# Grid embedding, graph convolutions, scanned token mixing and a rank-masked MLP

A Trainium2 kernel in raw Bass, and a series of changes to it. Each change is traced through the code, then its result is given.

The kernel embeds sixteen images in eight pairs, with one image of a pair on partitions 0 to 63 and the other on 64 to 127. It builds an adjacency matrix from one-hot edges and runs three graph convolutions on it. Four token mixers follow, each a convolution plus a chunked scan, and then an MLP masked by a radix selection. The five engines run separate instruction streams, and only hand-counted semaphores order them. SBUF regions are reused under several names: `XS` holds `XIN`, `AGG`, `HID` and `YT`, and `XTB` holds the one-hot tiles, `DIAG`, `XT` and `GEL`. During embedding the tensor engine transposes into PSUM banks 0 to 2, the Scalar and Vector engines copy into `XT`, and matmuls accumulate into banks 4 and 5 in turn.

## The inputs

The reference program's inputs, by name, type and shape:

~~~text
x: float32 [16, 3, 224, 224]
L0_tok_W_embed: float32 [192, 64]
L0_tok_b_embed: float32 [64]
L0_tok_W_gcn: float32 [3, 64, 64]
L0_tok_b_gcn: float32 [3, 64]
L0_tok_W_out: float32 [64, 64]
L0_tok_b_out: float32 [64]
L0_tok_edge_index: int32 [2, 3024]
L0_attn_Win: float32 [64, 64]
L0_attn_bin_: float32 [64]
L0_attn_Wout: float32 [64, 64]
L0_attn_bout: float32 [64]
L0_attn_A: float32 [4, 64, 64]
L0_attn_Bm: float32 [4, 64, 64]
L0_attn_Cm: float32 [4, 64, 64]
L0_attn_Dm: float32 [4, 64, 64]
L0_ffn_attention_mask: float32 [8, 1, 1, 1024]
L0_ffn_wr: float32 [64, 1]
L0_ffn_br: float32 [1]
L0_ffn_w1: float32 [64, 256]
L0_ffn_b1: float32 [256]
L0_ffn_w2: float32 [256, 64]
L0_ffn_b2: float32 [64]
~~~

## The kernel

This version passes the check below. Parts that the changes do not touch are left out, as marked.

~~~python
from contextlib import ExitStack
import concourse.bass as bass
from concourse import mybir
F32 = mybir.dt.float32
BF16 = mybir.dt.bfloat16
I32 = mybir.dt.int32
ALU = mybir.AluOpType
ACT = mybir.ActivationFunctionType
AX = mybir.AxisListType
NB = 16
NP = NB // 2
HP = NP // 2
GRID = 28
N = GRID * GRID
TT = 112
NT = N // TT
HN = N // 2
CH = 64
LC = 28
NCH = N // LC
NG = 3
NL = 4
NE = 4 * GRID * (GRID - 1)
EC = 28
EP = NE // EC
ZW = LC + CH
QB = CH + 1
LEVELS = 5
SWC = LEVELS * CH + LC + CH
KK = N // 2 - 1
UNITS = 2 * NT
EPS = 1e-5
RADIX = [29, 26, 23, 20, 17, 14, 11, 8, 5, 2, 0]
def tower(nc, x, w_embed, b_embed, w_gcn, b_gcn, w_tok, b_tok, edges, w_in, b_in, w_out, b_out,
          A, B, C, D, wr, br, w1, b1, w2, b2, c_ident, c_sel, c_tri, c_sum, c_pos, c_digit, out):
    ctx = ExitStack()
    with ctx:
        def sb(name, shape, dt=F32):
            return ctx.enter_context(nc.sbuf_tensor(name, shape, dt))
        def sem(name):
            return ctx.enter_context(nc.semaphore(name))
        PS = ctx.enter_context(nc.psum_tensor("PS", [128, 8, 512], F32))
        UC = sb("UC", [128, NP, N])
        UCF = UC[:, :, :].rearrange("p g n -> p (g n)")
        BIG = sb("BIG", [128, 2 * NT * NB * CH])
        T = BIG[0:TT, 0:NT * NB * CH].rearrange("p (k b c) -> p k b c", k=NT, b=NB)
        RES = BIG[0:TT, NT * NB * CH:].rearrange("p (k b c) -> p k b c", k=NT, b=NB)
        HW = BIG[0:TT, 0:NT * NB * CH].rearrange("p (k g m) -> p k g m", k=NT, g=NP)
        Q0 = 2 * NT * NB * CH - NL * (LC + 1) * QB
        Q = BIG[0:CH, Q0:].rearrange("p (l q c) -> p l q c", l=NL, q=LC + 1)
        XS = sb("XS", [128, 2 * 2 * 1792])
        XIN = XS[0:84, :].rearrange("p (s w) -> p s w", s=2)
        XP = BIG[0:84, 0:7168].rearrange("p (s g q) -> p s g q", s=2, g=GRID)
        HID = XS[:, 0:8 * N].rearrange("p (s c n) -> p s c n", s=2, c=4)
        XTB = sb("XTB", [128, 2 * 3 * HN])
        XT = XTB[:, :].rearrange("p (s c g i) -> p s c g i", s=2, c=3, g=14)
        ONE = XTB[:, :].bitcast(BF16)
        EYEW = ONE[0:TT, 0:2 * N]
        OSRC = ONE[0:EP, 2 * N:4 * N].rearrange("p (s n) -> p s n", s=2)
        ODST = ONE[0:EP, 4 * N:4 * N + 2 * HN].rearrange("p (s n) -> p s n", s=2)
        GEL = XTB[0:TT, 0:1024].rearrange("p (s c) -> p s c", s=2)
        CM = sb("CM", [128, NT * N])
        ADJ = CM[0:TT, :].rearrange("p (k n) -> p k n", k=NT)
        RW = CM[:, 0:2 * LC * ZW].rearrange("p (a q z) -> p a q z", a=2, q=LC)
        R = sb("R", [128, NL, LC, QB])
        SWA = sb("SWA", [128, NL, SWC])
        SWS = sb("SWS", [128, LEVELS, 128])
        SW = sb("SW", [128, 2, LC + CH])
        POS = sb("POS", [128, N])
        IOTA = sb("IOTA", [128, N])
        IDENT = sb("IDENT", [128, 128])
        II = sb("II", [64, 128])
        SELF = sb("SELF", [24, 512], BF16)
        TRI = sb("TRI", [TT, 2 * TT], BF16)
        SUMM = sb("SUMM", [128, 129])
        DIG = sb("DIG", [128, len(RADIX)], I32)
        ONES = sb("ONES", [128, 129])
        WE = sb("WE", [128, 3, 128])
        WG = sb("WG", [128, NG, 128])
        WL = sb("WL", [128, 3, 128])
        RF = R[:, :, :, :].rearrange("p l q c -> p (l q c)")
        W1 = RF[:, 0:512].rearrange("p (q m) -> p q m", q=4)
        W2 = RF[:, 512:1024].rearrange("p (q m) -> p q m", q=4)
        WR = RF[:, 1024:2048].rearrange("p (g m) -> p g m", g=NP)
        BIAS = sb("BIAS", [128, 10])
        BROW = sb("BROW", [TT, 4, CH])
        U2 = UC[0:64, :, :].rearrange("p g n -> p (g n)")
        PAR = U2[:, 0:2048].rearrange("p (l m c) -> p l m c", l=NL, m=4)
        WIO = U2[:, 2048:2304].rearrange("p (m c) -> p m c", m=2)
        PN = U2[:, 2304:2816].rearrange("p (t l c) -> p t l c", t=2, l=NL)
        PNN = U2[:, 2816:3328].rearrange("p (l c) -> p l c", l=NL)
        EI = sb("EI", [EP, 2, EC], I32)
        EF = sb("EF", [EP, 2, EC])
        DG = sb("DG", [TT, 4, NT])
        DIAG = XTB[0:TT, 0:N].rearrange("p (k t) -> p k t", k=NT)
        DROW = sb("DROW", [128, N])
        AGG = XS[:, 0:2 * N].rearrange("p (s n) -> p s n", s=2)
        ST = POS[0:TT, 0:672].rearrange("p (h u s) -> p h u s", h=2, s=6)
        LNS = sb("LNS", [TT, 5, 56])
        MEAN = sb("MEAN", [TT, 2, 56])
        RSTD = sb("RSTD", [TT, 2, 56])
        ES = sb("ES", [TT, 128])
        SC = sb("SC", [128, 2, HP, LC + 1])
        SX = sb("SX", [128, HP, LC])
        ZF = sb("ZF", [TT, 3, 56])
        ZB = sb("ZB", [TT, 3, 56], BF16)
        Z3 = sb("Z3", [24, 2, N], BF16)
        WROW = CM[:, 0:N]
        JUNK = CM[:, N:2 * N]
        GTR = CM[0:NB, 2 * N:3 * N]
        EQR = CM[0:NB, 3 * N:4 * N]
        KEY = sb("KEY", [128, 4], I32)
        CNT = sb("CNT", [128, 2])
        PREF = sb("PREF", [128, 2], I32)
        WTOK = sb("WTOK", [TT, NT, NB])
        GEB = sb("GEB", [TT, 2, NT, NB], BF16)
        GSUM = sb("GSUM", [TT, NB])
        GSB = sb("GSB", [TT, NB], BF16)
        WM = sb("WM", [TT, NT, NB])
        YT = XS[0:TT, 8 * N:8 * N + 512]
        SF = IOTA[0:24, 0:512]
        par_in = sem("par_in")
        wts_in = sem("wts_in")
        mlp_in = sem("mlp_in")
        zeroed = sem("zeroed")
        edge_in = sem("edge_in")
        x_in = [sem("x_in0"), sem("x_in1")]
        x_perm = sem("x_perm")
        pre_mm = sem("pre_mm")
        pre_ev = sem("pre_ev")
# ... lines 131 to 171 left out
        y_mm = sem("y_mm")
        y_ev = sem("y_ev")
        stored = sem("stored")
        block = ctx.enter_context(nc.Block())
        prep = []
        def product(mms, copies, after):
            prep.append((mms, copies, after))
            return len(prep) - 1
        def bank(i):
            return PS[:, i % 8, :]
        def build_prep():
            p = len(prep)
            b = bank(p)
            last = product([(b[0:64, l:l + 1], PAR[:, l, 2, 0:64], ONES[0:64, 128:129]) for l in range(NL)],
                           [(Q[:, l, 0, 64:65], b[0:64, l:l + 1]) for l in range(NL)], -1)
            b = bank(len(prep))
            product([(b[:, 64 * j:64 * j + 64], WIO[:, j, :], IDENT[0:64, 0:64]) for j in range(2)],
                    [(WL[64 * a:64 * a + 64, 1 + j, 64 * a:64 * a + 64], b[64 * a:64 * a + 64, 64 * j:64 * j + 64])
                     for j in range(2) for a in range(2)], -1)
            b = bank(len(prep))
            product([(b[:, 64 * l:64 * l + 64], PAR[:, l, 3, :], IDENT[0:64, 0:64]) for l in range(NL)],
                    [(SWA[:, :, LEVELS * CH + LC:SWC], b[:, 0:256].rearrange("p (l c) -> p l c", l=NL))], -1)
            power = [PAR[:, l, 0, 0:64] for l in range(NL)]
            m = 1
            while m < LC + 1:
                w = min(m, LC + 1 - m)
                for l in range(NL):
                    for q in range(0, w, 7):
                        n = min(7, w - q)
                        b = bank(len(prep))
                        o = b[0:64, 0:n * QB].rearrange("p (q c) -> p q c", q=n)
                        step = product([(o, power[l], Q[:, l, q:q + n, :])],
                                       [(Q[:, l, m + q:m + q + n, :], o)], last)
                if 2 * m < LC + 1:
                    b = bank(len(prep))
                    turn = (m.bit_length()) % 2
                    step = product([(b[0:64, 64 * l:64 * l + 64], Q[:, l, m, 0:64], power[l]) for l in range(NL)],
                                   [(PN[:, turn, :, :], b[0:64, 0:256].rearrange("p (l c) -> p l c", l=NL))], step)
                    power = [PN[:, turn, l, :] for l in range(NL)]
                last = step
                m *= 2
            for l in range(NL):
                for q in range(0, LC, 7):
                    b = bank(len(prep))
                    o = b[:, 0:7 * QB].rearrange("p (q c) -> p q c", q=7)
                    product([(o, PAR[:, l, 1, :], Q[:, l, q:q + 7, :])], [(R[:, l, q:q + 7, :], o)], last)
            b = bank(len(prep))
            product([(b[:, LC * l:LC * l + LC], II[:, :], Q[:, l, 0:LC, 64]) for l in range(NL)],
                    [(SWA[:, :, LEVELS * CH:LEVELS * CH + LC], b[:, 0:NL * LC].rearrange("p (l c) -> p l c", l=NL))], last)
            b = bank(len(prep))
            last = product([(b[0:64, 128 * l:128 * l + 128], Q[:, l, LC, 0:64], II[:, :]) for l in range(NL)],
                           [(PNN[:, :, :], b[0:64, :].rearrange("p (l c) -> p l c", l=NL))], last)
            b = bank(len(prep))
            last = product([(b[:, 64 * l:64 * l + 64], II[:, :], Q[:, l, LC, 0:64]) for l in range(NL)],
                           [(SWA[:, :, 0:64], b[:, 0:256].rearrange("p (l c) -> p l c", l=NL))], last)
            for r in range(1, LEVELS):
                b = bank(len(prep))
                nxt = product([(b[:, 64 * l:64 * l + 64], PNN[:, l, :], SWA[0:64, l, 64 * r - 64:64 * r]) for l in range(NL)],
                              [(SWA[:, :, 64 * r:64 * r + 64], b[:, 0:256].rearrange("p (l c) -> p l c", l=NL))], last)
                if r < LEVELS - 1:
                    b = bank(len(prep))
                    last = product([(b[0:64, 128 * l:128 * l + 128], SWA[0:64, l, 64 * r - 64:64 * r], PNN[:, l, :]) for l in range(NL)],
                                   [(PNN[:, :, :], b[0:64, :].rearrange("p (l c) -> p l c", l=NL))], nxt)
                else:
                    last = nxt
        build_prep()
        NPREP = len(prep)
# ... lines 239 to 248 left out
        for a in range(2):
            s = slice(64 * a, 64 * a + 64)
            loads += [
                (BIAS[s, 0:1], b_embed.unsqueeze(1)), (BIAS[s, 1:4], b_gcn.rearrange("l c -> c l")),
                (BIAS[s, 4:8], b1.rearrange("(q c) -> c q", c=64)),
                (WE[s, :, s], w_embed.rearrange("(c q) m -> q c m", c=3)),
                (WG[s, :, s], w_gcn.rearrange("l c m -> c l m")),
                (WL[s, 0, s], w_tok),
            ]
        sel_f = SF
        tri_f = IOTA[0:TT, 512:512 + 2 * TT]
        @block.sync
        def _(sp):
            for l in range(NL):
                sp.dma_start(PAR[:, l, 0, 0:64], A[l]).then_inc(par_in, 16)
                sp.dma_start(PAR[:, l, 1, 0:64], B[l]).then_inc(par_in, 16)
                sp.dma_start(PAR[:, l, 1, 64:128], B[l]).then_inc(par_in, 16)
                sp.dma_start(PAR[:, l, 2, 0:64], C[l]).then_inc(par_in, 16)
                sp.dma_start(PAR[:, l, 3, 0:64], D[l]).then_inc(par_in, 16)
                sp.dma_start(PAR[:, l, 3, 64:128], D[l]).then_inc(par_in, 16)
                sp.dma_start(Q[:, l, 0, 0:64], c_ident[0:64, 0:64]).then_inc(par_in, 16)
            sp.dma_start(EI[:, :, :], edges.rearrange("s (p j) -> p s j", p=EP)).then_inc(edge_in, 16)
            sp.dma_start(sel_f[0:24, :], c_sel).then_inc(edge_in, 16)
            sp.dma_start(tri_f[:, 0:TT], c_tri).then_inc(edge_in, 16)
            for i in range(2):
                for a in range(2):
                    sp.dma_start(XIN[:, i, a * 1792:a * 1792 + 1792], x_v[2 * i + a]).then_inc(x_in[i], 16)
            sp.wait_ge(zeroed, 1)
            for dst, src in loads:
                sp.dma_start(dst, src, allow_slow_non_contiguous=True).then_inc(wts_in, 16)
            for g in range(2, NP):
                sp.wait_ge(x_perm, g - 1)
                for a in range(2):
                    sp.dma_start(XIN[:, g % 2, a * 1792:a * 1792 + 1792], x_v[2 * g + a]).then_inc(x_in[g % 2], 16)
            for l in range(NL):
                for h in range(2):
                    sp.wait_ge(z_split, 2 * l + h + 1)
                    if l > 0:
                        sp.wait_ge(tok_mm, (1 + l) * UNITS + (h + 1) * NT)
                    for part in range(3):
                        for a in range(2):
                            dst = Z3[8 * part + a:8 * part + 8:2, h, :].rearrange("g (c j) -> g c j", j=LC)
                            sp.dma_start(dst, ZB[:, part, LC * a:LC * a + LC]).then_inc(z_in, 16)
            sp.wait_ge(zeroed, 3)
            for a in range(2):
                s = slice(64 * a, 64 * a + 64)
                sp.dma_start(W1[s, :, s], w1.rearrange("c (q m) -> c q m", m=64)).then_inc(mlp_in, 16)
                sp.dma_start(W2[s, :, s], w2.rearrange("(q c) m -> c q m", c=64)).then_inc(mlp_in, 16)
                for g in range(NP):
                    sp.dma_start(WR[s, g, 2 * g + a:128:16], wr.broadcast_to([64, 8]),
                                 allow_slow_non_contiguous=True).then_inc(mlp_in, 16)
            for g in range(NP):
                sp.wait_ge(y_ev, 2 * g + 2)
                for a in range(2):
                    sp.dma_start(out_v[:, :, 2 * g + a, :], T[:, :, 2 * g + a, :]).then_inc(stored, 16)
            sp.wait_ge(stored, 16 * NB)
        NLOADS = len(loads)
        NMLP = NB + 4
        def unit(k, h):
            return k, slice(8 * h, 8 * h + 8)
        @block.tensor
        def _(pe):
            mm = nc.tensor.matmul
            SXF = SX[:, :, :].rearrange("p g c -> p (g c)")
            pe.wait_ge(par_in, 16 * 7 * NL)
            pe.wait_ge(wts_in, 16 * NLOADS)
            pe.wait_ge(zeroed, 2)
            for n, (mms, _, after) in enumerate(prep):
                need = max(after, n - 8)
# ... lines 318 to 324 left out
            for s in range(2):
# ... lines 326 to 332 left out
                with nc.tensor.Fori(0, EC // 2) as c:
                    for j in range(2):
                        pe.wait_ge(hot, c * 2 + (s * EC + j + 1))
                        for k in range(NT):
                            last = mm(PS[0:TT, k, 0:HN], OSRC[:, j, TT * k:TT * k + TT], ODST[:, j, :],
                                      start=False, stop=True, skip_group_check=True)
                        last.then_inc(hot_mm, 1)
            pe.wait_ge(adj_ev, 2 * NT)
            for k in range(NT):
                for j in range(NT):
                    last = mm(PS[0:TT, 0, k:k + 1], ADJ[:, j, TT * k:TT * k + TT], ONES[0:TT, 0:1],
                              start=(j == 0), stop=(j == NT - 1))
            last.then_inc(deg_mm, 1)
            pe.wait_ge(eye_set, 4)
            for k in range(NT):
                last = mm(PS[:, 1 + k // 4, TT * (k % 4):TT * (k % 4) + TT], ONES[0:TT, 0:128], DIAG[:, k, :],
                          start=True, stop=True)
                if k == 0:
                    last.then_inc(emb_mm, 2)
            last.then_inc(deg_mm, 1)
            pe.wait_ge(eye_set, 5)
            def embed_pair(i, s):
                pe.wait_ge(x_perm, i * 2 + s + 1)
                for half in range(2):
                    for q in range(3):
                        for t in range(5 if q < 2 else 4):
                            col = 14 * half + 5 * q + t
                            last = nc.tensor.transpose(PS[:, q, 84 * t:84 * t + 84], XP[:, s, col, :], IDENT[0:84, 0:84])
                        last.then_inc(emb_t, 1)
                    pe.wait_ge(emb_tv, i * 8 + 4 * s + 2 * half + 2)
                    pe.wait_ge(emb_tw, i * 4 + 2 * s + half + 1)
                    e = 2 * s + half
                    pe.wait_ge(emb_ev, i * 4 + (e + 1))
                    for c in range(3):
                        last = mm(PS[:, 4 + e % 2, 0:HN], WE[:, c, :], XT[:, half, c, :, :],
                                  start=(c == 0), stop=(c == 2))
                    last.then_inc(emb_mm, 1)
            with nc.tensor.Fori(0, NP // 2) as i:
                embed_pair(i, 0)
                embed_pair(i, 1)
            for l in range(NG):
                for h in range(2):
                    if l == 0:
                        pe.wait_ge(emb_ev, 2 * NP + 2)
                    else:
                        pe.wait_ge(h_ready, (l - 1) * NP + HP * (h + 1))
                    for k in range(NT):
                        n = l * UNITS + h * NT + k
                        if n >= 2:
                            pe.wait_ge(hw_ev, n - 1)
                        for g in range(HP):
                            last = mm(PS[0:TT, n % 2, 128 * g:128 * g + 128], UC[:, HP * h + g, TT * k:TT * k + TT],
                                      WG[:, l, :], start=True, stop=True)
                        last.then_inc(hw_mm, 1)
                for g in range(NP):
                    n = l * NP + g
                    pe.wait_ge(hw_ev, l * UNITS + (g // HP + 1) * NT)
                    if n >= 2:
# ... lines 391 to 396 left out
            def tok_stage(s, w, ready):
                for h in range(2):
                    for k in range(NT):
                        n = s * UNITS + h * NT + k
                        ready(h, k)
                        if n >= 2:
                            pe.wait_ge(tok_ev, n - 1)
                        for g in range(HP):
                            last = mm(PS[0:TT, n % 2, 128 * g:128 * g + 128], UC[:, HP * h + g, TT * k:TT * k + TT],
                                      w, start=True, stop=True)
                        last.then_inc(tok_mm, 1)
            def transposes(r, h):
                for k in range(NT):
# ... lines 410 to 419 left out
                    last.then_inc(tp_mm, 1)
            tok_stage(0, WL[:, 0, :], lambda h, k: pe.wait_ge(h_ready, (NG - 1) * NP + HP * (h + 1)))
            for h in range(2):
                transposes(0, h)
# ... lines 424 to 426 left out
            def mixer_half(l, h):
                pe.wait_ge(uc_ready, (l + 1) * UNITS + (h + 1) * NT)
                pe.wait_ge(staged, l + 1)
                if not isinstance(l, int) or l > 0:
                    pe.wait_ge(z_ev, 2 * l + h - 1)
# ... lines 432 to 479 left out
            def radix(r):
                pe.wait_ge(cnt_rd, r + 1)
                mm(PS[:, 6, 0:1], SUMM[:, 0:128], CNT[:, 1:2], start=True, stop=True).then_inc(rad_mm, 1)
            def mlp_pair(g):
                for q in range(4):
# ... lines 485 to 490 left out
                for s in range(2):
                    n = 2 * g + s
                    pe.wait_ge(f_ev, 8 * g + 8)
                    if n >= 2:
                        pe.wait_ge(y_ev, n - 1)
                    for k in range(4 * s, min(4 * s + 4, NT)):
                        for q in range(4):
# ... lines 498 to 511 left out
            for k in range(NT - 1):
                mm(o[:, k + 1:NT, :], TRI[:, TT:2 * TT],
                   GEB[:, 1, k:k + 1, :].broadcast_to([TT, NT - 1 - k, NB]), start=False, stop=True, skip_group_check=True)
            mm(o, TRI[:, TT:2 * TT], GSB[:, :].unsqueeze(1).broadcast_to([TT, NT, NB]), start=False, stop=True,
               skip_group_check=True).then_inc(msk_mm, 1)
            for g in range(NP):
                mlp_pair(g)
        @block.scalar
        def _(act):
            with nc.scalar.Fori(0, NP // 2) as i:
                for s in range(2):
                    for half in range(2):
                        act.wait_ge(emb_mm, i * 4 + (2 * s + half + 1))
                        for q in (0, 2):
                            act.wait_ge(emb_t, i * 12 + 6 * s + 3 * half + q + 1)
                            n = 5 if q < 2 else 4
                            dst = XT[:, half, :, 5 * q:5 * q + n, :]
                            src = PS[:, q, 0:84 * n].rearrange("p (g c i) -> p c g i", g=n, c=3)
                            nc.scalar.copy(dst, src).then_inc(emb_tv, 1)
            for l in range(NG):
                for g in range(NP):
                    n = l * NP + g
                    act.wait_ge(agg_sc, n + 1)
                    nc.scalar.activation(UC[:, g, :], AGG[:, n % 2, :], ACT.Relu,
                                         bias=BIAS[:, 1 + l:2 + l]).then_inc(h_ready, 1)
            def to_uc(r, h):
                for k in range(NT):
                    n = r * UNITS + h * NT + k
                    act.wait_ge(tp_mm, n + 1)
                    nc.scalar.copy(UC[:, HP * h:HP * h + HP, TT * k:TT * k + TT],
                                   PS[:, 2 + (h * NT + k) % 2, 0:HP * TT].rearrange("p (g t) -> p g t", g=HP))\
                        .then_inc(uc_ready, 1)
# ... lines 544 to 546 left out
            def mixer_half(l, h):
                act.wait_ge(conv_mm, 2 * l + h + 1)
                if not isinstance(l, int) or l > 0 or h > 0:
                    act.wait_ge(scan_mm, 6 * (2 * l + h))
                nc.scalar.copy(ES[:, :].rearrange("p (a c) -> p a c", a=2),
                               PS[0:TT, 4 + h, 0:2 * ZW].rearrange("p (a z) -> p a z", a=2)[:, :, LC:ZW]).then_inc(es_ev, 1)
                m0 = 6 * (2 * l + h)
                for r in range(6):
                    act.wait_ge(scan_mm, m0 + r + 1)
                    if r < 2:
                        act.wait_ge(zeroed, 2)
                        if not isinstance(l, int) or l > 0 or h > 0:
                            act.wait_ge(z_mm, 2 * l + h)
                    src = PS[:, 6 + r % 2, 0:TT].rearrange("p (g c) -> p g c", g=HP)
                    if r < LEVELS:
                        nc.scalar.copy(SC[:, r % 2, :, 1:LC + 1], src).then_inc(scan_ev, 1)
                    else:
                        nc.scalar.copy(SX[:, :, 1:LC], src[:, :, 0:LC - 1]).then_inc(scan_ev, 1)
                act.wait_ge(z_mm, 2 * l + h + 1)
                if not isinstance(l, int) or l > 0 or h > 0:
                    act.wait_ge(z_split, 2 * l + h)
                nc.scalar.copy(ZF[:, 0, :].rearrange("p (a j) -> p a j", a=2),
                               PS[0:TT, 4 + h, 0:2 * ZW].rearrange("p (a z) -> p a z", a=2)[:, :, 0:LC]).then_inc(z_ev, 1)
                for k in range(NT):
                    n = (2 + l) * UNITS + h * NT + k
                    u = l * UNITS + h * NT + k
                    act.wait_ge(tok_mm, n + 1)
                    if not isinstance(l, int) or u >= 2:
                        act.wait_ge(gel_used, u - 1)
                    nc.scalar.activation(GEL[:, (h * NT + k) % 2, :], PS[0:TT, (h * NT + k) % 2, :], ACT.Gelu).then_inc(tok_ev, 1)
            for l in range(NL):
# ... lines 578 to 585 left out
            for g in range(NP):
                if g >= 2:
                    act.wait_ge(y_mm, 2 * g - 2)
                for q in range(4):
                    for s in range(2):
                        n = 8 * g + 2 * q + s
                        act.wait_ge(f_mm, n + 1)
                        nc.scalar.activation(HID[:, g % 2, q, HN * s:HN * s + HN], PS[:, n % 2, 0:HN],
                                             ACT.Gelu_apprx_tanh, bias=BIAS[:, 4 + q:5 + q]).then_inc(f_ev, 1)
        @block.gpsimd
        def _(pool):
            chain = [0]
            def link(ins):
                chain[0] += 1
                ins.then_inc(pool_ch, 1)
                pool.wait_ge(pool_ch, chain[0])
            g_ = nc.gpsimd
            for buf in (WE, WG, WL):
                link(g_.memset(buf[:], 0.0))
            g_.memset(ONES[:, 0:128], 1.0)
            link(g_.memset(BIAS[:, :], 0.0))
            g_.memset(ONES[:, 128:129], 1.0 / CH).then_inc(zeroed, 1)
            g_.memset(SW[:, :, :], 0.0)
            g_.memset(SWS[:, :, :], 0.0)
            g_.memset(SX[:, :, :], 0.0)
            g_.memset(SC[:, :, :, :], 0.0).then_inc(zeroed, 1)
            link(g_.memset(EYEW[:, :], 0.0))
            link(g_.affine_select(out=EYEW[:, :], in_=EYEW[:, :], compare_op=ALU.not_equal, fill=1.0, base=N,
                             pattern=[[-1, 2 * N]], channel_multiplier=1))
            pool.wait_ge(edge_in, 48)
            link(g_.tensor_copy(SELF[:, :], sel_f[0:24, :]))
            link(g_.tensor_copy(TRI[:, 0:TT], tri_f[:, 0:TT]))
            link(g_.memset(TRI[:, TT:2 * TT], 1.0))
            link(g_.iota(IOTA[:, :], pattern=[[1, N]], base=0, channel_multiplier=0,
                         allow_small_or_imprecise_dtypes=True))
            g_.memset(GSUM[:, :], 0.0).then_inc(eye_set, 2)
            for g in range(NP):
                pool.wait_ge(x_in[g % 2], 32 * (g // 2 + 1))
                if g == 0:
                    pool.wait_ge(pre_ev, NPREP)
                    pool.wait_ge(pre_mm, NPREP)
                if g >= 2:
                    pool.wait_ge(emb_t, 6 * (g - 1))
                g_.tensor_copy(XP[:, g % 2, :, :].rearrange("p g (a j) -> p g a j", a=16),
                               XIN[:, g % 2, :].rearrange("p (a g j) -> p g a j", a=16, g=GRID)).then_inc(x_perm, 1)
            def stage(l):
                for a in range(2):
                    s = slice(64 * a, 64 * a + 64)
                    g_.tensor_copy(SWS[s, :, s], SWA[s, l, 0:LEVELS * CH].rearrange("p (r c) -> p r c", r=LEVELS))
                    link(g_.tensor_copy(SW[s, a, :], SWA[s, l, LEVELS * CH:SWC]))
                    flat = RW[s, a, :, :].rearrange("p q z -> p (q z)")
                    diag = bass.AP(tensor=flat.tensor, offset=flat.offset + LC, ap=[list(flat.ap[0]), [ZW - 1, LC], [1, LC]])
                    link(g_.tensor_copy(diag, R[s, l, :, CH].unsqueeze(1).broadcast_to([64, LC, LC])))
                    ins = g_.tensor_copy(RW[s, a, :, LC:ZW], R[s, l, :, 0:CH])
                    if a == 0:
                        link(ins)
                ins.then_inc(staged, 1)
                pool.wait_ge(staged, l + 1)
            pool.wait_ge(agg_mm, NG * NP)
            link(g_.memset(RW[:, :, :, :], 0.0))
            pool.wait_ge(pre_ev, NPREP)
            stage(0)
            for h in range(2):
                pool.wait_ge(t_ready, (h + 1) * NT)
                rv = RES[:, :, 8 * h:8 * h + 8, :]
                for k in range(NT):
                    ins = g_.tensor_tensor(rv[:, k], rv[:, k], BROW[:, 2, :].unsqueeze(1).broadcast_to([TT, 8, CH]), ALU.add)
                ins.then_inc(res_b, 1)
            for l in range(NL):
                for h in range(2):
                    pool.wait_ge(z_ev, 2 * l + h + 1)
                    if l > 0 or h > 0:
                        pool.wait_ge(z_in, 96 * (2 * l + h))
                    link(g_.tensor_copy(ZB[:, 0, :], ZF[:, 0, :]))
                    link(g_.tensor_tensor(ZF[:, 1, :], ZF[:, 0, :], ZB[:, 0, :], ALU.subtract))
                    link(g_.tensor_copy(ZB[:, 1, :], ZF[:, 1, :]))
                    g_.tensor_tensor(ZB[:, 2, :], ZF[:, 1, :], ZB[:, 1, :], ALU.subtract).then_inc(z_split, 1)
                    for k in range(NT):
                        u = l * UNITS + h * NT + k
                        pool.wait_ge(tok_ev, 2 * UNITS + u + 1)
                        tv = T[:, k, 8 * h:8 * h + 8, :]
                        g_.tensor_tensor(tv, tv, GEL[:, (h * NT + k) % 2, :].rearrange("p (b c) -> p b c", b=8),
                                         ALU.add).then_inc(gel_used, 1)
                if l + 1 < NL:
                    pool.wait_ge(tok_mm, (3 + l) * UNITS)
                    stage(l + 1)
                    if l + 2 == NL:
                        g_.memset(RF[:, 0:2048], 0.0).then_inc(zeroed, 1)
            for h in range(2):
                pool.wait_ge(t_ready, 5 * UNITS + (h + 1) * NT)
                for k in range(NT):
                    rv = RES[:, k, 8 * h:8 * h + 8, :]
                    ins = g_.tensor_tensor(rv, rv, T[:, k, 8 * h:8 * h + 8, :], ALU.add)
                ins.then_inc(res_b, 1)
        @block.vector
        def _(dve):
            chain = [0]
            v_ = nc.vector
            def link(ins):
                chain[0] += 1
                ins.then_inc(dve_ch, 1)
                dve.wait_ge(dve_ch, chain[0])
            def rsqrt(v, y, t):
                link(v_.tensor_scalar(t.bitcast(I32), v.bitcast(I32), 1, None, ALU.logical_shift_right))
                link(v_.tensor_scalar(y.bitcast(I32), t.bitcast(I32), -1.0, float(0x5f3759df), ALU.mult, ALU.add))
                for _ in range(3):
                    link(v_.scalar_tensor_tensor(out=t, in0=y, scalar=-0.5, in1=y, op0=ALU.mult, op1=ALU.mult))
                    link(v_.tensor_tensor(t, t, v, ALU.mult))
                    link(v_.scalar_tensor_tensor(out=y, in0=t, scalar=1.5, in1=y, op0=ALU.add, op1=ALU.mult))
# ... lines 695 to 702 left out
            for s in range(2):
                with nc.vector.Fori(0, EC // 2) as c:
                    for j in range(2):
                        dve.wait_ge(hot_mm, c * 2 + (s * EC + j + 1))
                        v_.tensor_scalar(OSRC[:, j, :], IOTA[0:EP, :], EF[:, 0, bass.ds(c * 2 + j, 1)], None, ALU.is_equal)
                        v_.tensor_scalar(ODST[:, j, :], IOTA[0:EP, HN * s:HN * s + HN], EF[:, 1, bass.ds(c * 2 + j, 1)], None,
                                         ALU.is_equal).then_inc(hot, 1)
                dve.wait_ge(hot_mm, (s + 1) * EC + 2)
                for k in range(NT):
                    v_.tensor_copy(ADJ[:, k, HN * s:HN * s + HN], PS[0:TT, k, 0:HN]).then_inc(adj_ev, 1)
            dve.wait_ge(deg_mm, 1)
            link(v_.tensor_copy(DG[:, 0, :], PS[0:TT, 0, 0:NT]))
            rsqrt(DG[:, 0, :], DG[:, 1, :], DG[:, 2, :])
            for k in range(NT):
                ins = v_.tensor_scalar(DIAG[:, k, :], IDENT[0:TT, 0:TT], DG[:, 1, k:k + 1], None, ALU.mult)
            ins.then_inc(eye_set, 1)
            dve.wait_ge(deg_mm, 2)
            v_.tensor_copy(DROW[:, 0:4 * TT], PS[:, 1, 0:4 * TT]).then_inc(emb_ev, 2)
            v_.tensor_copy(DROW[:, 4 * TT:N], PS[:, 2, 0:3 * TT]).then_inc(eye_set, 1)
            with nc.vector.Fori(0, NP // 2) as i:
                for s in range(2):
                    for half in range(2):
                        e = 2 * s + half
                        dve.wait_ge(emb_mm, i * 4 + (e + 1))
                        dve.wait_ge(emb_t, i * 12 + 6 * s + 3 * half + 2)
                        v_.tensor_copy(XT[:, half, :, 5:10, :],
                                       PS[:, 1, 0:420].rearrange("p (g c i) -> p c g i", g=5, c=3)).then_inc(emb_tw, 1)
                        dve.wait_ge(emb_mm, i * 4 + (e + 3))
                        dst = UC[:, bass.ds(i * 2 + s, 1), :].rearrange("p a (i g) -> p (a g) i", i=GRID)[:, 14 * half:14 * half + 14, :]
                        pos = POS[:, :].rearrange("p (i g) -> p g i", i=GRID)[:, 14 * half:14 * half + 14, :]
                        src = PS[:, 4 + e % 2, 0:HN].rearrange("p (g i) -> p g i", g=14)
                        v_.scalar_tensor_tensor(out=dst, in0=src, scalar=BIAS[:, 0:1], in1=pos, op0=ALU.add,
                                                op1=ALU.add).then_inc(emb_ev, 1)
            for l in range(NG):
                for h in range(2):
                    for k in range(NT):
                        n = l * UNITS + h * NT + k
                        dve.wait_ge(hw_mm, n + 1)
                        if h == 0 and k == 0 and l > 0:
                            dve.wait_ge(agg_mm, l * NP)
                        v_.tensor_scalar(HW[:, k, HP * h:HP * h + HP, :].rearrange("p g m -> p (g m)"), PS[0:TT, n % 2, :],
                                         DG[:, 1, k:k + 1], None, ALU.mult).then_inc(hw_ev, 1)
                for g in range(NP):
# ... lines 746 to 750 left out
                    v_.tensor_tensor(AGG[:, n % 2, :].rearrange("p (s j) -> p s j", s=2), PS[:, b0:b0 + 2, 0:HN],
                                     DROW[:, :].rearrange("p (s j) -> p s j", s=2), ALU.mult).then_inc(agg_sc, 1)
            def norm(h, src, ready, done):
                for k in range(NT):
# ... lines 755 to 778 left out
            def row(j):
                return BROW[:, j, :].unsqueeze(1).broadcast_to([TT, 8, CH])
# ... lines 781 to 837 left out
            dve.wait_ge(msk_mm, 2)
            few = YT[:, 0:TT].rearrange("p (k b) -> p k b", k=NT)
            o = PS[0:TT, 7, 0:NT * NB].rearrange("p (k b) -> p k b", k=NT)
            link(v_.scalar_tensor_tensor(out=few, in0=o, scalar=float(KK), in1=GEB[:, 1, :, :], op0=ALU.is_lt, op1=ALU.mult))
            link(v_.tensor_tensor(few, few, GEB[:, 0, :, :], ALU.add))
            link(v_.tensor_tensor(WM[:, :, :], few, WTOK[:, :, :], ALU.mult))
            for g in range(NP):
                for s in range(2):
                    nk = 4 if s == 0 else 3
                    dve.wait_ge(y_mm, 2 * g + s + 1)
                    if g == 0 and s == 0:
                        dve.wait_ge(res_b, 4)
                        dve.wait_ge(tp_mm, 7 * UNITS)
                    if g or s:
                        dve.wait_ge(y_ev, 2 * g + s)
                    src = PS[0:TT, 2 + s, 0:128 * nk].rearrange("p (k c) -> p k c", c=CH)
                    yt = YT[:, 0:128 * nk]
                    y3 = yt.rearrange("p (k c) -> p k c", c=CH)
                    link(v_.tensor_tensor(y3, src, BROW[:, 3, :].unsqueeze(1).broadcast_to([TT, 2 * nk, CH]), ALU.add))
                    y4 = yt.rearrange("p (k a c) -> p k a c", a=2, c=CH)
                    k0 = 4 * s
                    link(v_.tensor_tensor(y4, y4, WM[:, k0:k0 + nk, 2 * g:2 * g + 2].unsqueeze(3).broadcast_to([TT, nk, 2, CH]), ALU.mult))
                    v_.tensor_tensor(T[:, k0:k0 + nk, 2 * g:2 * g + 2, :], y4, RES[:, k0:k0 + nk, 2 * g:2 * g + 2, :],
                                     ALU.add).then_inc(y_ev, 1)
_INS = ["x", "L0_tok_W_embed", "L0_tok_b_embed", "L0_tok_W_gcn", "L0_tok_b_gcn", "L0_tok_W_out", "L0_tok_b_out",
        "L0_tok_edge_index", "L0_attn_Win", "L0_attn_bin_", "L0_attn_Wout", "L0_attn_bout", "L0_attn_A", "L0_attn_Bm",
# ... lines 864 to 885 left out
def kernel(**inputs):
# ... lines 887 to 892 left out
    for name, value in given:
        a = np.ascontiguousarray(value)
        arrays[f"in_{name}"] = a
        args.append(nc.dram_tensor(f"in_{name}", a.shape, mybir.dt.from_np(a.dtype), kind="ExternalInput").ap())
    out = nc.dram_tensor("out_0", (NB, N, CH), F32, kind="ExternalOutput").ap()
# ... lines 898 to 901 left out
~~~

## The check

Each version is built for the chip and then run in the instruction-level simulator with its race detector on. The run must end, and the outputs must be finite and agree with the reference within bounds. A version can fail by a data race (a PSUM bank conflict among them), a semaphore race, a deadlock, NaN or inf, wrong values, a read of memory that it has not written, or a refusal by the build. The simulator fills memory that was never written with NaN and refuses most reads of bytes that still belong to an earlier tile.

## Change 1, to the kernel above

~~~diff
--- before.py
+++ after.py
@@ -74,7 +74,7 @@
         TRI = sb("TRI", [TT, 2 * TT], BF16)
         SUMM = sb("SUMM", [128, 129])
         DIG = sb("DIG", [128, len(RADIX)], I32)
-        ONES = sb("ONES", [128, 129])
+        ONES = sb("ONES", [128, 128])
         WE = sb("WE", [128, 3, 128])
         WG = sb("WG", [128, NG, 128])
         WL = sb("WL", [128, 3, 128])
@@ -117,8 +117,7 @@
         GSUM = sb("GSUM", [TT, NB])
         GSB = sb("GSB", [TT, NB], BF16)
         WM = sb("WM", [TT, NT, NB])
-        YT = XS[0:TT, 8 * N:8 * N + 512]
-        SF = IOTA[0:24, 0:512]
+        YT = IOTA[0:TT, 0:512]
         par_in = sem("par_in")
         wts_in = sem("wts_in")
         mlp_in = sem("mlp_in")
@@ -182,7 +181,7 @@
         def build_prep():
             p = len(prep)
             b = bank(p)
-            last = product([(b[0:64, l:l + 1], PAR[:, l, 2, 0:64], ONES[0:64, 128:129]) for l in range(NL)],
+            last = product([(b[0:64, l:l + 1], PAR[:, l, 2, 0:64], ONES[0:64, 64:65]) for l in range(NL)],
                            [(Q[:, l, 0, 64:65], b[0:64, l:l + 1]) for l in range(NL)], -1)
             b = bank(len(prep))
             product([(b[:, 64 * j:64 * j + 64], WIO[:, j, :], IDENT[0:64, 0:64]) for j in range(2)],
@@ -255,7 +254,7 @@
                 (WG[s, :, s], w_gcn.rearrange("l c m -> c l m")),
                 (WL[s, 0, s], w_tok),
             ]
-        sel_f = SF
+        sel_f = YT
         tri_f = IOTA[0:TT, 512:512 + 2 * TT]
         @block.sync
         def _(sp):
@@ -345,10 +344,8 @@
             last.then_inc(deg_mm, 1)
             pe.wait_ge(eye_set, 4)
             for k in range(NT):
-                last = mm(PS[:, 1 + k // 4, TT * (k % 4):TT * (k % 4) + TT], ONES[0:TT, 0:128], DIAG[:, k, :],
+                last = mm(PS[:, 1 + k // 4, TT * (k % 4):TT * (k % 4) + TT], ONES[0:TT, :], DIAG[:, k, :],
                           start=True, stop=True)
-                if k == 0:
-                    last.then_inc(emb_mm, 2)
             last.then_inc(deg_mm, 1)
             pe.wait_ge(eye_set, 5)
             def embed_pair(i, s):
@@ -362,7 +359,7 @@
                     pe.wait_ge(emb_tv, i * 8 + 4 * s + 2 * half + 2)
                     pe.wait_ge(emb_tw, i * 4 + 2 * s + half + 1)
                     e = 2 * s + half
-                    pe.wait_ge(emb_ev, i * 4 + (e + 1))
+                    pe.wait_ge(emb_ev, i * 4 + max(e - 1, 0))
                     for c in range(3):
                         last = mm(PS[:, 4 + e % 2, 0:HN], WE[:, c, :], XT[:, half, c, :, :],
                                   start=(c == 0), stop=(c == 2))
@@ -373,7 +370,7 @@
             for l in range(NG):
                 for h in range(2):
                     if l == 0:
-                        pe.wait_ge(emb_ev, 2 * NP + 2)
+                        pe.wait_ge(emb_ev, 2 * NP)
                     else:
                         pe.wait_ge(h_ready, (l - 1) * NP + HP * (h + 1))
                     for k in range(NT):
@@ -521,7 +518,7 @@
             with nc.scalar.Fori(0, NP // 2) as i:
                 for s in range(2):
                     for half in range(2):
-                        act.wait_ge(emb_mm, i * 4 + (2 * s + half + 1))
+                        act.wait_ge(emb_mm, i * 4 + max(2 * s + half - 1, 0))
                         for q in (0, 2):
                             act.wait_ge(emb_t, i * 12 + 6 * s + 3 * half + q + 1)
                             n = 5 if q < 2 else 4
@@ -602,9 +599,10 @@
             g_ = nc.gpsimd
             for buf in (WE, WG, WL):
                 link(g_.memset(buf[:], 0.0))
-            g_.memset(ONES[:, 0:128], 1.0)
+            g_.memset(ONES[:, 65:128], 1.0)
+            g_.memset(ONES[:, 0:64], 1.0)
             link(g_.memset(BIAS[:, :], 0.0))
-            g_.memset(ONES[:, 128:129], 1.0 / CH).then_inc(zeroed, 1)
+            g_.memset(ONES[:, 64:65], 1.0 / 64).then_inc(zeroed, 1)
             g_.memset(SW[:, :, :], 0.0)
             g_.memset(SWS[:, :, :], 0.0)
             g_.memset(SX[:, :, :], 0.0)
@@ -717,17 +715,17 @@
                 ins = v_.tensor_scalar(DIAG[:, k, :], IDENT[0:TT, 0:TT], DG[:, 1, k:k + 1], None, ALU.mult)
             ins.then_inc(eye_set, 1)
             dve.wait_ge(deg_mm, 2)
-            v_.tensor_copy(DROW[:, 0:4 * TT], PS[:, 1, 0:4 * TT]).then_inc(emb_ev, 2)
+            v_.tensor_copy(DROW[:, 0:4 * TT], PS[:, 1, 0:4 * TT])
             v_.tensor_copy(DROW[:, 4 * TT:N], PS[:, 2, 0:3 * TT]).then_inc(eye_set, 1)
             with nc.vector.Fori(0, NP // 2) as i:
                 for s in range(2):
                     for half in range(2):
                         e = 2 * s + half
-                        dve.wait_ge(emb_mm, i * 4 + (e + 1))
+                        dve.wait_ge(emb_mm, i * 4 + max(e - 1, 0))
                         dve.wait_ge(emb_t, i * 12 + 6 * s + 3 * half + 2)
                         v_.tensor_copy(XT[:, half, :, 5:10, :],
                                        PS[:, 1, 0:420].rearrange("p (g c i) -> p c g i", g=5, c=3)).then_inc(emb_tw, 1)
-                        dve.wait_ge(emb_mm, i * 4 + (e + 3))
+                        dve.wait_ge(emb_mm, i * 4 + e + 1)
                         dst = UC[:, bass.ds(i * 2 + s, 1), :].rearrange("p a (i g) -> p (a g) i", i=GRID)[:, 14 * half:14 * half + 14, :]
                         pos = POS[:, :].rearrange("p (i g) -> p g i", i=GRID)[:, 14 * half:14 * half + 14, :]
                         src = PS[:, 4 + e % 2, 0:HN].rearrange("p (g i) -> p g i", g=14)
@@ -848,8 +846,6 @@
                     if g == 0 and s == 0:
                         dve.wait_ge(res_b, 4)
                         dve.wait_ge(tp_mm, 7 * UNITS)
-                    if g or s:
-                        dve.wait_ge(y_ev, 2 * g + s)
                     src = PS[0:TT, 2 + s, 0:128 * nk].rearrange("p (k c) -> p k c", c=CH)
                     yt = YT[:, 0:128 * nk]
                     y3 = yt.rearrange("p (k c) -> p k c", c=CH)
~~~

It drops the initial `emb_mm`/`emb_ev` credit and rewrites the waits counting it, moves the `1.0 / 64` constant into column 64 of a 128-column `ONES`, places `YT` in `IOTA`, and removes a `y_ev` wait. Two things are to be checked: whether every row of `DROW` still receives the unscaled `DIAG` values through `ONES`, and whether each rewrite of `YT` follows the preceding add's read of it.

The stationary operand of the `DROW` matmuls is `ONES[0:TT, :]`, so output partition m is the `DIAG` row weighted by column m of `ONES`. The memsets put 1.0 in columns 0 to 63 and 65 to 127, and `1.0 / 64` in column 64. Row 64 of `DROW` is therefore 64 times too small. This is a fault of values, and outputs are compared only once the run has ended.

`YT` is one buffer, `IOTA[0:TT, 0:512]`, for all sixteen trips of g and s. In each trip two linked operations rewrite and scale it. Then the add into `T` reads it through `y4` and raises only `y_ev`, so `dve_ch` does not cover the add.

The next trip writes `YT` after `dve.wait_ge(y_mm, 2 * g + s + 1)`. For g = 0, s = 1 that asks for 2, and the tensor engine waits on `y_ev` only when `n >= 2`, so nothing ties this count to the first add. The 384-column write can meet the 512-column read still in progress. The run stops on this race in `IOTA` before any value is compared.

Verdict: it fails with a data race.

Result: the version failed with a data race.

~~~text
RaceCondition: Single-core race (core 0)
WRITE(IOTA) without proper synchronization with prior op READ(IOTA) which is DVE instruction #2291, but this WRITE is only synchronized with DVE instructions through #2290.
Prior Instruction I-7347 : DVE TensorTensor wait:S[dve_ch]>=323 out=[dt.float32@BIG_set:[[14336, 112], [1024, 4], [1, 128]]] in=[dt.float32@IOTA_set:[[784, 112], [1, 512]], dt.float32@BIG_set+7168:[[14336, 112], [1024, 4], [1, 128]]] op=AluOpType.add  update:S[y_ev]++1
Current Instruction I-7349 : DVE TensorTensor wait:S[y_mm]>=2 out=[dt.float32@IOTA_set:[[784, 112], [1, 384]]] in=[dt.float32@PS_set+1536:[[4096, 112], [1, 384]], dt.float32@BROW_set+192:[[256, 112], [0, 6], [1, 64]]] op=AluOpType.add  update:S[dve_ch]++1
~~~

## Change 2, to the kernel above

~~~diff
--- before.py
+++ after.py
@@ -255,7 +255,7 @@
                 (WG[s, :, s], w_gcn.rearrange("l c m -> c l m")),
                 (WL[s, 0, s], w_tok),
             ]
-        sel_f = SF
+        sel_f = YT
         tri_f = IOTA[0:TT, 512:512 + 2 * TT]
         @block.sync
         def _(sp):
@@ -347,8 +347,6 @@
             for k in range(NT):
                 last = mm(PS[:, 1 + k // 4, TT * (k % 4):TT * (k % 4) + TT], ONES[0:TT, 0:128], DIAG[:, k, :],
                           start=True, stop=True)
-                if k == 0:
-                    last.then_inc(emb_mm, 2)
             last.then_inc(deg_mm, 1)
             pe.wait_ge(eye_set, 5)
             def embed_pair(i, s):
@@ -362,7 +360,7 @@
                     pe.wait_ge(emb_tv, i * 8 + 4 * s + 2 * half + 2)
                     pe.wait_ge(emb_tw, i * 4 + 2 * s + half + 1)
                     e = 2 * s + half
-                    pe.wait_ge(emb_ev, i * 4 + (e + 1))
+                    pe.wait_ge(emb_ev, i * 4 + max(e - 1, 0))
                     for c in range(3):
                         last = mm(PS[:, 4 + e % 2, 0:HN], WE[:, c, :], XT[:, half, c, :, :],
                                   start=(c == 0), stop=(c == 2))
@@ -373,7 +371,7 @@
             for l in range(NG):
                 for h in range(2):
                     if l == 0:
-                        pe.wait_ge(emb_ev, 2 * NP + 2)
+                        pe.wait_ge(emb_ev, 2 * NP)
                     else:
                         pe.wait_ge(h_ready, (l - 1) * NP + HP * (h + 1))
                     for k in range(NT):
@@ -521,7 +519,7 @@
             with nc.scalar.Fori(0, NP // 2) as i:
                 for s in range(2):
                     for half in range(2):
-                        act.wait_ge(emb_mm, i * 4 + (2 * s + half + 1))
+                        act.wait_ge(emb_mm, i * 4 + max(2 * s + half - 1, 0))
                         for q in (0, 2):
                             act.wait_ge(emb_t, i * 12 + 6 * s + 3 * half + q + 1)
                             n = 5 if q < 2 else 4
@@ -717,17 +715,17 @@
                 ins = v_.tensor_scalar(DIAG[:, k, :], IDENT[0:TT, 0:TT], DG[:, 1, k:k + 1], None, ALU.mult)
             ins.then_inc(eye_set, 1)
             dve.wait_ge(deg_mm, 2)
-            v_.tensor_copy(DROW[:, 0:4 * TT], PS[:, 1, 0:4 * TT]).then_inc(emb_ev, 2)
+            v_.tensor_copy(DROW[:, 0:4 * TT], PS[:, 1, 0:4 * TT])
             v_.tensor_copy(DROW[:, 4 * TT:N], PS[:, 2, 0:3 * TT]).then_inc(eye_set, 1)
             with nc.vector.Fori(0, NP // 2) as i:
                 for s in range(2):
                     for half in range(2):
                         e = 2 * s + half
-                        dve.wait_ge(emb_mm, i * 4 + (e + 1))
+                        dve.wait_ge(emb_mm, i * 4 + max(e - 1, 0))
                         dve.wait_ge(emb_t, i * 12 + 6 * s + 3 * half + 2)
                         v_.tensor_copy(XT[:, half, :, 5:10, :],
                                        PS[:, 1, 0:420].rearrange("p (g c i) -> p c g i", g=5, c=3)).then_inc(emb_tw, 1)
-                        dve.wait_ge(emb_mm, i * 4 + (e + 3))
+                        dve.wait_ge(emb_mm, i * 4 + e + 1)
                         dst = UC[:, bass.ds(i * 2 + s, 1), :].rearrange("p a (i g) -> p (a g) i", i=GRID)[:, 14 * half:14 * half + 14, :]
                         pos = POS[:, :].rearrange("p (i g) -> p g i", i=GRID)[:, 14 * half:14 * half + 14, :]
                         src = PS[:, 4 + e % 2, 0:HN].rearrange("p (g i) -> p g i", g=14)
~~~

It loads `c_sel` through `YT` instead of `SF`, removes the initial credit of 2 on `emb_mm` and `emb_ev`, and rewrites the embedding waits to match. Two things are to be checked: whether the `YT` bytes hold only `c_sel` from its load until the copy into `SELF`, and whether each half of `XT` is rewritten only after the matmuls reading it finish.

`YT` is `XS[0:TT, 8 * N:8 * N + 512]`, columns 6272 to 6783 of `XS`, and `c_sel` lands on its partitions 0 to 23. `XIN` overlays the same tensor. Its slot 1 spans columns 3584 to 7167, and the half with a = 1 covers columns 5376 to 7167 on 84 partitions, which includes every `c_sel` byte.

The sync engine issues `sp.dma_start(sel_f[0:24, :], c_sel)` and then the four `XIN` loads, with no `sp.wait_ge` between them. The Trainium skill's DMA page says that sharing a queue does not order two DMAs; only a wait on the first one's completion semaphore does. The load for i = 1, a = 1 waits neither for `edge_in` nor for the Pool copy into `SELF`. Two DMA writes therefore race on `XS`, and `SELF` can receive image data.

Each half of `XT` serves matmul groups E = 4i + e of one parity. The copies for group E wait for at least E - 1 on `emb_mm`, the count that group E - 2 leaves. That place holds, and the load decides.

Verdict: it fails with a data race.

Result: the version failed with a data race.

~~~text
RaceCondition: Single-core race (core 0)
WRITE(XS) without proper synchronization with prior op WRITE(XS) that updates edge_in to 32, but this WRITE only waited on edge_in >= 0. Both are SDMA packets (numbered per (queue, engine) ring, over the whole run, in the order their producers registered them): prior is packets on HWDGE queue of SP (qSPDynamicHW) engines 0,1,2,3,4,5,6,7,8,9,10,11 (#29 on engine 0); current is packets on HWDGE queue of SP (qSPDynamicHW) engines 0,1,2,3,4,5,6,7,8,9,10,11,12,13 (#34 on engine 0): the two DMAs spray these bytes over their engines differently (or the simulator does not know which engine moves which [cut]
[cut]
~~~

## Change 3, to the kernel above

~~~diff
--- before.py
+++ after.py
@@ -74,7 +74,7 @@
         TRI = sb("TRI", [TT, 2 * TT], BF16)
         SUMM = sb("SUMM", [128, 129])
         DIG = sb("DIG", [128, len(RADIX)], I32)
-        ONES = sb("ONES", [128, 129])
+        ONES = sb("ONES", [128, 128])
         WE = sb("WE", [128, 3, 128])
         WG = sb("WG", [128, NG, 128])
         WL = sb("WL", [128, 3, 128])
@@ -182,7 +182,7 @@
         def build_prep():
             p = len(prep)
             b = bank(p)
-            last = product([(b[0:64, l:l + 1], PAR[:, l, 2, 0:64], ONES[0:64, 128:129]) for l in range(NL)],
+            last = product([(b[0:64, l:l + 1], PAR[:, l, 2, 0:64], ONES[0:64, 64:65]) for l in range(NL)],
                            [(Q[:, l, 0, 64:65], b[0:64, l:l + 1]) for l in range(NL)], -1)
             b = bank(len(prep))
             product([(b[:, 64 * j:64 * j + 64], WIO[:, j, :], IDENT[0:64, 0:64]) for j in range(2)],
@@ -345,10 +345,8 @@
             last.then_inc(deg_mm, 1)
             pe.wait_ge(eye_set, 4)
             for k in range(NT):
-                last = mm(PS[:, 1 + k // 4, TT * (k % 4):TT * (k % 4) + TT], ONES[0:TT, 0:128], DIAG[:, k, :],
+                last = mm(PS[:, 1 + k // 4, TT * (k % 4):TT * (k % 4) + TT], ONES[0:TT, :], DIAG[:, k, :],
                           start=True, stop=True)
-                if k == 0:
-                    last.then_inc(emb_mm, 2)
             last.then_inc(deg_mm, 1)
             pe.wait_ge(eye_set, 5)
             def embed_pair(i, s):
@@ -362,7 +360,7 @@
                     pe.wait_ge(emb_tv, i * 8 + 4 * s + 2 * half + 2)
                     pe.wait_ge(emb_tw, i * 4 + 2 * s + half + 1)
                     e = 2 * s + half
-                    pe.wait_ge(emb_ev, i * 4 + (e + 1))
+                    pe.wait_ge(emb_ev, i * 4 + max(e - 1, 0))
                     for c in range(3):
                         last = mm(PS[:, 4 + e % 2, 0:HN], WE[:, c, :], XT[:, half, c, :, :],
                                   start=(c == 0), stop=(c == 2))
@@ -373,7 +371,7 @@
             for l in range(NG):
                 for h in range(2):
                     if l == 0:
-                        pe.wait_ge(emb_ev, 2 * NP + 2)
+                        pe.wait_ge(emb_ev, 2 * NP)
                     else:
                         pe.wait_ge(h_ready, (l - 1) * NP + HP * (h + 1))
                     for k in range(NT):
@@ -521,7 +519,7 @@
             with nc.scalar.Fori(0, NP // 2) as i:
                 for s in range(2):
                     for half in range(2):
-                        act.wait_ge(emb_mm, i * 4 + (2 * s + half + 1))
+                        act.wait_ge(emb_mm, i * 4 + max(2 * s + half - 1, 0))
                         for q in (0, 2):
                             act.wait_ge(emb_t, i * 12 + 6 * s + 3 * half + q + 1)
                             n = 5 if q < 2 else 4
@@ -602,9 +600,10 @@
             g_ = nc.gpsimd
             for buf in (WE, WG, WL):
                 link(g_.memset(buf[:], 0.0))
-            g_.memset(ONES[:, 0:128], 1.0)
+            g_.memset(ONES[:, 65:128], 1.0)
+            g_.memset(ONES[:, 0:64], 1.0)
             link(g_.memset(BIAS[:, :], 0.0))
-            g_.memset(ONES[:, 128:129], 1.0 / CH).then_inc(zeroed, 1)
+            g_.memset(ONES[:, 64:65], 1.0 / 64).then_inc(zeroed, 1)
             g_.memset(SW[:, :, :], 0.0)
             g_.memset(SWS[:, :, :], 0.0)
             g_.memset(SX[:, :, :], 0.0)
@@ -717,17 +716,17 @@
                 ins = v_.tensor_scalar(DIAG[:, k, :], IDENT[0:TT, 0:TT], DG[:, 1, k:k + 1], None, ALU.mult)
             ins.then_inc(eye_set, 1)
             dve.wait_ge(deg_mm, 2)
-            v_.tensor_copy(DROW[:, 0:4 * TT], PS[:, 1, 0:4 * TT]).then_inc(emb_ev, 2)
+            v_.tensor_copy(DROW[:, 0:4 * TT], PS[:, 1, 0:4 * TT])
             v_.tensor_copy(DROW[:, 4 * TT:N], PS[:, 2, 0:3 * TT]).then_inc(eye_set, 1)
             with nc.vector.Fori(0, NP // 2) as i:
                 for s in range(2):
                     for half in range(2):
                         e = 2 * s + half
-                        dve.wait_ge(emb_mm, i * 4 + (e + 1))
+                        dve.wait_ge(emb_mm, i * 4 + max(e - 1, 0))
                         dve.wait_ge(emb_t, i * 12 + 6 * s + 3 * half + 2)
                         v_.tensor_copy(XT[:, half, :, 5:10, :],
                                        PS[:, 1, 0:420].rearrange("p (g c i) -> p c g i", g=5, c=3)).then_inc(emb_tw, 1)
-                        dve.wait_ge(emb_mm, i * 4 + (e + 3))
+                        dve.wait_ge(emb_mm, i * 4 + e + 1)
                         dst = UC[:, bass.ds(i * 2 + s, 1), :].rearrange("p a (i g) -> p (a g) i", i=GRID)[:, 14 * half:14 * half + 14, :]
                         pos = POS[:, :].rearrange("p (i g) -> p g i", i=GRID)[:, 14 * half:14 * half + 14, :]
                         src = PS[:, 4 + e % 2, 0:HN].rearrange("p (g i) -> p g i", g=14)
~~~

It shrinks `ONES` to 128 columns with `1.0 / 64` in column 64, points `build_prep` there, and removes the initial `emb_mm`/`emb_ev` credit with matching wait changes. Two things are to be checked: whether the rewritten `emb_ev` waits protect PSUM banks 4 and 5 until they are read, and whether the `ONES[0:TT, :]` matmuls give every partition of `DROW` the same unscaled row.

Embedding group E = 4i + e writes bank 4 + e % 2, last used by group E - 2. The Vector read of that group raises `emb_ev` to E - 1 now that no credit is added. The matmuls wait for `i * 4 + max(e - 1, 0)`, which is E - 1 for e from 1 to 3 and E for e = 0. The Vector read waits for `i * 4 + e + 1` on `emb_mm`, its own group's count. Banks 4 and 5 are protected.

A matmul computes the transposed stationary operand times the moving one, so partition m of the `DROW` product is the sum over k of `ONES[k, m]` times `DIAG[k, n]`. Column 64 of `ONES` holds `1.0 / 64`, which suits `build_prep`, but `ONES[0:TT, :]` also feeds it to these matmuls. Partition 64 of `DROW` receives every degree factor divided by 64, while the other 127 partitions receive it whole.

Partition 64 is the first channel of the second image in each pair. `AGG` multiplies by `DROW` in all three layers, and `WG` spreads the damaged channel over that image's 64 channels. The outputs are wrong.

Verdict: it gives wrong values.

Result: the version gave wrong values.

~~~text
output 0 (16, 784, 64): relative error 1.598e-01 (under 2e-2 is asked for); farthest at (3, 145, 6): 12.789008140563965 for 1.8677042722702026
~~~

## Change 4, to the kernel above

~~~diff
--- before.py
+++ after.py
@@ -521,7 +521,7 @@
             with nc.scalar.Fori(0, NP // 2) as i:
                 for s in range(2):
                     for half in range(2):
-                        act.wait_ge(emb_mm, i * 4 + (2 * s + half + 1))
+                        act.wait_ge(emb_mm, i * 4 + max(2 * s + half - 1, 0))
                         for q in (0, 2):
                             act.wait_ge(emb_t, i * 12 + 6 * s + 3 * half + q + 1)
                             n = 5 if q < 2 else 4
~~~

It lowers the `emb_mm` count that the Scalar engine awaits before copying into `XT`, while the initial increment of 2 on `emb_mm` stays. Two things are to be checked: whether each Scalar copy into a half of `XT` follows the last matmul that read that half, and whether the first such copy follows the last read of `DIAG`, which shares `XTB`.

Matmul group E = 4i + 2s + half reads `XT[:, half, c, :, :]`, and the Scalar copies for group E overwrite what group E - 2 read. `emb_mm` starts from the credit of 2, so for i = 0 the four new waits ask for at most 2 and the credit alone satisfies them. The next wait is `act.wait_ge(emb_t, i * 12 + 6 * s + 3 * half + q + 1)`. Each group raises `emb_t` three times, so q = 0 demands 3E + 1, the first transpose batch of group E itself.

`embed_pair` issues that batch after the matmuls of group E - 1. The Trainium skill's TensorE page says that matmuls complete in program order and that a transpose is a matmul in transpose mode. Groups E - 1 and E - 2 have therefore finished reading when the copy starts.

`DIAG` occupies the first 784 columns of `XTB`, under half 0 of `XT`. Its seven matmuls precede every transpose of `embed_pair` on the tensor queue. The first copy needs `emb_t` at 1, which a later transpose raises, so all seven reads are complete.

Verdict: it passes the check.

Result: the version passed the check.

## Change 5, to the kernel above

~~~diff
--- before.py
+++ after.py
@@ -723,7 +723,7 @@
                 for s in range(2):
                     for half in range(2):
                         e = 2 * s + half
-                        dve.wait_ge(emb_mm, i * 4 + (e + 1))
+                        dve.wait_ge(emb_mm, i * 4 + max(e - 1, 0))
                         dve.wait_ge(emb_t, i * 12 + 6 * s + 3 * half + 2)
                         v_.tensor_copy(XT[:, half, :, 5:10, :],
                                        PS[:, 1, 0:420].rearrange("p (g c i) -> p c g i", g=5, c=3)).then_inc(emb_tw, 1)
~~~

It lowers the `emb_mm` count that the Vector engine awaits before its copy into `XT[:, half, :, 5:10, :]`, while the initial increment of 2 on `emb_mm` stays. Two things are to be checked: whether the remaining waits on `emb_mm` and `emb_t` place each copy after the last matmul reading that half of `XT`, and whether the first copy follows the last read of `DIAG` in `XTB`.

With E = 4i + e, matmul group E raises `emb_mm` to E + 3, because the count starts from the credit of 2. The Vector copy for group E overwrites a half last read by group E - 2. The lowered wait asks for E - 1 when e is 1 to 3, which covers only E - 3 groups and does not order the copy alone.

The Vector queue has already waited further. In the preceding pass, `dve.wait_ge(emb_mm, i * 4 + (e + 3))` asked for E + 2. Less the credit, that is E finished groups, numbers 0 to E - 1. The wait on `emb_t` also demands 3E + 2, the second transpose batch of group E, which the tensor engine issues after group E - 1. Every copy follows the read of group E - 2.

The first copy has no preceding pass. `DIAG` lies in the first 784 columns of `XTB`, under half 0 of `XT`. The last `DIAG` matmul raises `deg_mm` to 2, and the Vector engine passes `dve.wait_ge(deg_mm, 2)` before it enters the loop. The reads of `DIAG` are complete by then.

Verdict: it passes the check.

Result: the version passed the check.
